# Cross-attention with residual, layer norm and quantised squared-ReLU gated feed-forward

A Trainium2 kernel in raw Bass, and a series of changes to it. Each change is traced through the code, then its result is given.

The kernel runs 16 tiles of 128 rows through a first layer norm, eight-head cross-attention with a residual, a second layer norm, and a feed-forward stage with ternary weights and rounded activations. PE does the transposes and matmuls into eight PSUM banks; ACT does exponentials, copies, ReLU and squares; DVE does maxima, statistics, residuals and quantiser scales; Pool does powers, the softmax normalisation, centring and rounding. Each engine has its own in-order stream, written as a prologue, a loop of paired tiles and an epilogue, with `step` for attention and `ff_step` for the feed-forward on ACT, DVE and PE. Most working buffers have two slots chosen by `u`, the parity of the tile. Order between engines comes from semaphores: a compute producer adds one on completion, a DMA adds 16, and most consumers wait for counts computed from the tile number `t`.

## The inputs

The reference program's inputs, by name, type and shape:

~~~text
x: float32 [2, 1024, 256]
ctx_768: float32 [2, 77, 192]
L0_xattn_Wq: float32 [256, 512]
L0_xattn_Wk: float32 [192, 512]
L0_xattn_Wv: float32 [192, 512]
L0_xattn_Wo: float32 [512, 256]
L0_xattn_bo: float32 [256]
L0_ffn_w_gate: float32 [1024, 256]
L0_ffn_w_up: float32 [1024, 256]
L0_ffn_w_down: float32 [256, 1024]
~~~

## The kernel

This version passes the check below.

~~~python
from contextlib import ExitStack
import concourse.bass as bass
from concourse import mybir
F32 = mybir.dt.float32
F32R = mybir.dt.float32r
F16 = mybir.dt.float16
BF16 = mybir.dt.bfloat16
ALU = mybir.AluOpType
ACT = mybir.ActivationFunctionType
AX_X = mybir.AxisListType.X
P = 128
B, S, D = 2, 1024, 256
CTX, DC = 77, 192
H, DH = 8, 64
INNER = H * DH
FF = 1024
PER_BATCH = S // P
TILES = B * PER_BATCH
KD = D // P
KC = 2
PC = DC // KC
HC = INNER // P
ROWS = H * CTX
HALF = ROWS // 2
PT = 5
PAD = PT * P
KF = FF // P
HF = FF // 2
LN_EPS = 1e-5
Q_EPS = 1e-5
SCALE = DH ** -0.5
QMAX = 127.0
F16_ZERO = 1536.0
MAGIC = float(2 ** 23 + 0x6600)
ROUND = float(3 * 2 ** 22)
XG = 4
NG = TILES // XG
WCH = 6
WC = 1024
WARM_UP = 9
def build(nc, x, ctx_t, wq_t, wk, wv, wo, bo, wg_t, wu_t, wd_t, out):
    with ExitStack() as stack:
        def sb(name, shape, dt=F32):
            return stack.enter_context(nc.sbuf_tensor(name, shape, dt))
        def sem(name):
            return stack.enter_context(nc.semaphore(name))
        x_sb = sb("x_sb", [P, TILES, D])
        xc_sb = sb("xc_sb", [P, TILES, D])
        ctx_sb = sb("ctx_sb", [PC, KC, B * CTX])
        wq_sb = sb("wq_sb", [P, HC, D])
        wk_sb = sb("wk_sb", [PC, KC, INNER])
        wv_sb = sb("wv_sb", [PC, KC, INNER])
        wo_sb = sb("wo_sb", [P, HC, D])
        bo_sb = sb("bo_sb", [1, D])
        w_sb = sb("w_sb", [P, WCH, WC])
        w_q = sb("w_q", [P, WCH, WC], BF16)
        ident = sb("ident", [P, P])
        ident16 = sb("ident16", [P, P], F16)
        ones = sb("ones", [P, P])
        bias_row = sb("bias_row", [1, P])
        minus_half = sb("minus_half", [P, TILES])
        kv_t = sb("kv_t", [P, HC, B * CTX])
        v_diag = sb("v_diag", [P, B, HC, 2 * P])
        a_hi = sb("a_hi", [P, B, KD, ROWS], F32R)
        a_lo = sb("a_lo", [P, B, KD, ROWS], F32R)
        bw_hi = sb("bw_hi", [P, B, PT, D], F32R)
        bw_lo = sb("bw_lo", [P, B, PT, D], F32R)
        xn_sb = sb("xn_sb", [P, 2, D])
        xt_hi = sb("xt_hi", [P, 2, KD, P], F32R)
        xt_lo = sb("xt_lo", [P, 2, KD, P], F32R)
        expd = sb("expd", [P, 2, ROWS])
        probs = sb("probs", [P, 2, PAD])
        pt_hi = sb("pt_hi", [P, PT, P], F32R)
        pt_lo = sb("pt_lo", [P, PT, P], F32R)
        neg_max = sb("neg_max", [P, 2, H])
        exp_sum = sb("exp_sum", [P, 2, H])
        inv_sum = sb("inv_sum", [P, 2, H])
        stats = sb("stats", [P, TILES, 6])
        mv = sb("mv", [P, TILES, 2])
        var_eps = sb("var_eps", [P, TILES])
        rstd = sb("rstd", [P, TILES])
        stats2 = sb("stats2", [P, 2, 6])
        mv2 = sb("mv2", [P, 2, 2])
        var_eps2 = sb("var_eps2", [P, TILES])
        rstd2 = sb("rstd2", [P, TILES])
        w_abs = sb("w_abs", [P, WC * 2])
        w_sum = sb("w_sum", [P, 4])
        w_mean = sb("w_mean", [P, 4])
        w_scale = sb("w_scale", [P, WCH])
        w_gain = sb("w_gain", [P, 1])
        w_tmp = sb("w_tmp", [P, 2])
        x_amax = sb("x_amax", [P, TILES])
        x_step = sb("x_step", [P, TILES])
        x_inv = sb("x_inv", [P, TILES])
        x_mul = sb("x_mul", [P, TILES])
        x_step2 = sb("x_step2", [P, TILES])
        h_unit = sb("h_unit", [P, TILES])
        x_rounded = sb("x_rounded", [P, 2, D])
        xq_t = sb("xq_t", [P, 2, KD, P], BF16)
        g_relu = sb("g_relu", [P, 2, HF])
        g_sq = sb("g_sq", [P, 2, HF])
        h_sb = sb("h_sb", [P, 2, FF])
        h_least = sb("h_least", [P, TILES])
        h_unit_down = sb("h_unit_down", [P, TILES])
        h_amax = sb("h_amax", [P, 2])
        h_step = sb("h_step", [P, 2])
        h_mul = sb("h_mul", [P, 2])
        y_unit = sb("y_unit", [P, TILES])
        h_rounded = sb("h_rounded", [P, 2, FF])
        hq_t = sb("hq_t", [P, 2, KF, P], BF16)
        bank = [stack.enter_context(nc.psum_tensor(f"bank{n}", [P, 512], F32)) for n in range(8)]
        xt_ps = bank[6][:, 0:KD * P].rearrange("p (k q) -> p k q", k=KD)
        pt_ps = (bank[4][:, 0:3 * P], bank[5][:, 0:2 * P])
        PT_CUT = (slice(0, 3), slice(3, PT))
        ht_ps = [bank[4 + u][:, :].bitcast(F16) for u in range(2)]
        xq_ps = bank[6][:, 0:P].bitcast(F16)
        x_in = [sem(f"x_in{g}") for g in range(NG)]
        kq_in, vo_in, w_in = sem("kq_in"), sem("vo_in"), [sem(f"w_in{n}") for n in range(3)]
        ident_set, consts_set = sem("ident_set"), sem("consts_set")
        k_done, k_copied = sem("k_done"), sem("k_copied")
        v_done, v_copied, v_zeroed = sem("v_done"), sem("v_copied"), sem("v_zeroed")
        a_done, a_hi_done, a_lo_done = sem("a_done"), sem("a_hi_done"), sem("a_lo_done")
        bw_done, bw_hi_done, bw_lo_done = sem("bw_done"), sem("bw_hi_done"), sem("bw_lo_done")
        stats_done, mv_done, ve_done = sem("stats_done"), sem("mv_done"), sem("ve_done")
        rstd_done, xn_done = sem("rstd_done"), sem("xn_done")
        w_abs_done, w_sum_done, w_scaled = sem("w_abs_done"), sem("w_sum_done"), sem("w_scaled")
        w_consts = sem("w_consts")
        w_rounded, w_clipped, w_quantised = sem("w_rounded"), sem("w_clipped"), sem("w_quantised")
        pool_waited, dve_waited = sem("pool_waited"), sem("dve_waited")
        xt_done, xt_hi_done, xt_lo_done = sem("xt_done"), sem("xt_hi_done"), sem("xt_lo_done")
        scores_done, max_done, exp_done = sem("scores_done"), sem("max_done"), sem("exp_done")
        inv_done, probs_done = sem("inv_done"), sem("probs_done")
        pt_done, pt_hi_done, pt_lo_done = sem("pt_done"), sem("pt_hi_done"), sem("pt_lo_done")
        attn_done, x1_done = sem("attn_done"), sem("x1_done")
        stats2_done, ve2_done = sem("stats2_done"), sem("ve2_done")
        agg2_done, rstd2_done = sem("agg2_done"), sem("rstd2_done")
        xc_done, xamax_done = sem("xc_done"), sem("xamax_done")
        xcoef, least_done = sem("xcoef"), sem("least_done")
        xr_done, xqt_done, xqt_copied = sem("xr_done"), sem("xqt_done"), sem("xqt_copied")
        gate_up_done = sem("gate_up_done")
        relu_done, square_done, h_done = sem("relu_done"), sem("square_done"), sem("h_done")
        hamax_done, hstep_done, hmul_done = sem("hamax_done"), sem("hstep_done"), sem("hmul_done")
        yunit_done = sem("yunit_done")
        hr_done, ht_done, ht_copied = sem("hr_done"), sem("ht_done"), sem("ht_copied")
        down_done, y_done, stored = sem("down_done"), sem("y_done"), sem("stored")
        block = stack.enter_context(nc.Block())
        x_view = x.rearrange("b (p i) d -> p i b d", p=P)
        out_view = out.rearrange("b (p i) d -> p i b d", p=P)
        IG = XG // B
        def a_place(g):
            c, n = divmod(g, 4)
            first = n % 2 + 4 * (n // 2)
            return c, bank[g], slice(first, first + 3, 2)
        AG = 4 * KD
        def v_place(c):
            return bank[4 + c // 2][:, (c % 2) * B * CTX:(c % 2 + 1) * B * CTX]
        BW_GROUPS = [(b, kt, min(2, PT - kt), bank[(7, 4, 5)[kt // 2]]) for b in range(B) for kt in range(0, PT, 2)]
        BG = len(BW_GROUPS) // B
        def after(t, n):
            return not isinstance(t, int) or t >= n
        def inside(t):
            return not isinstance(t, int) or 0 <= t < TILES
        @block.sync
        def _(sp):
            def load_x(g):
                for b in range(B):
                    sp.dma_start(x_sb[:, g * XG + b:(g + 1) * XG:B, :],
                                 x_view[:, g * IG:(g + 1) * IG, b, :]).then_inc(x_in[g], 16)
            sp.dma_start(wk_sb[:, :, :], wk.rearrange("(c p) n -> p c n", p=PC)).then_inc(kq_in, 16)
            sp.dma_start(wq_sb[:, :, :], wq_t.rearrange("(c p) n -> p c n", p=P)).then_inc(kq_in, 16)
            load_x(0)
            load_x(1)
            for n, w in enumerate((wg_t, wu_t, wd_t)):
                sp.dma_start(w_sb[:, 2 * n:2 * n + 2, :].rearrange("p c n -> p (c n)").rearrange(
                    "p (k m) -> p k m", m=w.shape[1]), w.rearrange("(k p) m -> p k m", p=P)).then_inc(w_in[n], 16)
            load_x(2)
            load_x(3)
            with sp.Fori(0, PER_BATCH) as i:
                sp.wait_ge(y_done, i * B + B)
                for b in range(B):
                    sp.dma_start(out_view[:, bass.ds(i, 1), b, :],
                                 x_sb[:, bass.ds(i * B + b, 1), :]).then_inc(stored, 16)
            sp.wait_ge(stored, 16 * TILES)
        @block.gpsimd
        def _(pool):
            pool.memset(ident[:, :], 0.0).then_inc(ident_set, 1)
            pool.memset(ident16[:, :], 0.0).then_inc(ident_set, 1)
            pool.wait_ge(ident_set, 2)
            for m in (ident, ident16):
                pool.affine_select(out=m[:, :], in_=m[:, :], compare_op=ALU.not_equal, fill=1.0, base=0,
                                   pattern=[[-1, P]], channel_multiplier=1).then_inc(ident_set, 1)
            pool.memset(minus_half[:, :], -0.5).then_inc(consts_set, 1)
            pool.memset(probs[:, :, ROWS:PAD], 0.0).then_inc(consts_set, 1)
            pool.memset(bias_row[:, :], 0.0).then_inc(consts_set, 1)
            pool.memset(ones[:, :], 1.0).then_inc(consts_set, 1)
            pool.memset(v_diag[:, :, :, :], 0.0).then_inc(v_zeroed, 1)
            pool.wait_ge(consts_set, 4)
            pool.memset(probs[:, :, ROWS:ROWS + 1], 1.0).then_inc(consts_set, 1)
            pool.memset(bias_row[:, ROWS % P:ROWS % P + 1], 1.0).then_inc(consts_set, 1)
            def invert_std(g):
                tiles = slice(g * XG, (g + 1) * XG)
                pool.wait_ge(ve_done, g + 1)
                pool.tensor_tensor(rstd[:, tiles], var_eps[:, tiles], minus_half[:, tiles],
                                   ALU.pow).then_inc(rstd_done, 1)
            def normalise(t, u):
                pool.wait_ge(inv_done, t + 1)
                if after(t, 2):
                    pool.wait_ge(pt_done, 2 * t - 2)
                pool.tensor_tensor(probs[:, u, 0:ROWS].rearrange("p (h j) -> p h j", h=H),
                                   expd[:, u, :].rearrange("p (h j) -> p h j", h=H),
                                   inv_sum[:, u, :].unsqueeze(2).to_broadcast([P, H, CTX]),
                                   ALU.mult).then_inc(probs_done, 1)
            def centre(t, u):
                one = bass.ds(t, 1)
                pool.wait_ge(agg2_done, t + 1)
                pool.sem_inc(pool_waited, 1)
                pool.tensor_tensor(xc_sb[:, one, :], x_sb[:, one, :],
                                   mv2[:, u, 0:1].unsqueeze(1).to_broadcast([P, 1, D]),
                                   ALU.subtract).then_inc(xc_done, 1)
            def invert_std2(half):
                tiles = slice(half * PER_BATCH, (half + 1) * PER_BATCH)
                pool.wait_ge(ve2_done, (half + 1) * PER_BATCH)
                pool.tensor_tensor(rstd2[:, tiles], var_eps2[:, tiles], minus_half[:, tiles],
                                   ALU.pow).then_inc(rstd2_done, 1)
            for g in range(NG - 1):
                invert_std(g)
            normalise(0, 0)
            normalise(1, 1)
            invert_std(NG - 1)
            with pool.Fori(1, PER_BATCH - 1) as pair:
                t = 2 * pair
                for u in range(2):
                    normalise(t + u, u)
                    centre(t + u - 2, u)
            invert_std2(0)
            for t in range(TILES - 2, TILES + 2):
                if t < TILES:
                    normalise(t, t % 2)
                centre(t - 2, t % 2)
            invert_std2(1)
            def round_h(t, u):
                pool.wait_ge(hmul_done, t + 1)
                if after(t, 2):
                    pool.wait_ge(ht_done, t - 1)
                pool.sem_inc(pool_waited, 1)
                pool.tensor_scalar(h_rounded[:, u, :], h_sb[:, u, :], h_mul[:, u:u + 1], MAGIC, ALU.mult,
                                   ALU.add).then_inc(hr_done, 1)
            round_h(0, 0)
            round_h(1, 1)
            with pool.Fori(1, PER_BATCH) as pair:
                round_h(2 * pair, 0)
                round_h(2 * pair + 1, 1)
        @block.scalar
        def _(act):
            act.dma_start(ctx_sb[:, :, :], ctx_t.rearrange("(c p) n -> p c n", p=PC)).then_inc(kq_in, 16)
            act.dma_start(wv_sb[:, :, :], wv.rearrange("(c p) n -> p c n", p=PC)).then_inc(vo_in, 16)
            act.dma_start(wo_sb[:, :, :], wo.rearrange("(c p) n -> p c n", p=P)).then_inc(vo_in, 16)
            act.dma_start(bo_sb[:, :], bo.rearrange("(a n) -> a n", a=1)).then_inc(vo_in, 16)
            def split_xt(t, u):
                act.wait_ge(xt_done, t + 1)
                act.activation(xt_hi[:, u, :, :], xt_ps, ACT.Copy).then_inc(xt_hi_done, 1)
            def split_pt(t):
                for n in range(2):
                    act.wait_ge(pt_done, 2 * t + n + 1)
                    act.activation(pt_hi[:, PT_CUT[n], :], pt_ps[n].rearrange("p (k q) -> p k q", q=P),
                                   ACT.Copy).then_inc(pt_hi_done, 1)
            def exps(t, u, part):
                if part == 0:
                    act.wait_ge(max_done, t + 1)
                    if after(t, 2):
                        act.wait_ge(probs_done, t - 1)
                for h in range(part * H // 2, (part + 1) * H // 2):
                    ps = bank[2 * u + h // (H // 2)]
                    col = (h % (H // 2)) * CTX
                    last = act.activation(expd[:, u, h * CTX:(h + 1) * CTX], ps[:, col:col + CTX], ACT.Exp,
                                          bias=neg_max[:, u, h:h + 1], accum_out=exp_sum[:, u, h:h + 1])
                if part == 1:
                    last.then_inc(exp_done, 1)
            def split_bw(b):
                for n in range(b * BG, (b + 1) * BG):
                    _, kt, count, ps = BW_GROUPS[n]
                    act.wait_ge(bw_done, n + 1)
                    act.activation(bw_hi[:, b, kt:kt + count, :],
                                   ps[:, 0:count * D].rearrange("p (k d) -> p k d", k=count),
                                   ACT.Copy).then_inc(bw_hi_done, 1)
            def sum_w(n):
                act.wait_ge(w_in[n], 16)
                if n:
                    act.wait_ge(w_abs_done, n)
                act.activation(w_abs[:, :], w_sb[:, 2 * n:2 * n + 2, :].rearrange("p c n -> p (c n)"),
                               ACT.Abs, accum_out=w_sum[:, n:n + 1]).then_inc(w_abs_done, 1)
            def round_w(n):
                act.activation(w_sb[:, bass.ds(n, 1), :], w_sb[:, bass.ds(n, 1), :], ACT.Identity,
                               bias=w_tmp[:, 1:2], scale=w_scale[:, bass.ds(n, 1)]).then_inc(w_rounded, 1)
            def step(t, u):
                split_pt(t)
                if inside(t + 2):
                    exps(t + 2, u, 0)
                if inside(t + 4):
                    split_xt(t + 4, u)
                if inside(t + 2):
                    exps(t + 2, u, 1)
            act.wait_ge(k_done, 1)
            act.activation(kv_t[:, 0:3, :], bank[6][:, 0:3 * B * CTX].rearrange("p (c n) -> p c n", c=3),
                           ACT.Copy).then_inc(k_copied, 1)
            act.activation(kv_t[:, 3, :], bank[7][:, 0:B * CTX], ACT.Copy).then_inc(k_copied, 1)
            for g in range(AG):
                c, ps, heads = a_place(g)
                act.wait_ge(a_done, g + 1)
                act.activation(a_hi[:, :, c, :].rearrange("p b (h j) -> p h b j", h=H)[:, heads],
                               ps[:, 0:2 * B * CTX].rearrange("p (h b j) -> p h b j", h=2, b=B),
                               ACT.Copy, scale=SCALE).then_inc(a_hi_done, 1)
            split_xt(0, 0)
            act.wait_ge(v_done, 1)
            act.wait_ge(v_zeroed, 1)
            for c in range(2):
                for e in range(2):
                    col = (2 * CTX - P) * c + e * CTX
                    act.activation(v_diag[e * DH:(e + 1) * DH, :, c, col:col + CTX],
                                   v_place(c)[e * DH:(e + 1) * DH, :].rearrange("p (b j) -> p b j", b=B),
                                   ACT.Copy).then_inc(v_copied, 1)
            split_xt(1, 1)
            split_xt(2, 0)
            exps(0, 0, 0)
            exps(0, 0, 1)
            split_bw(0)
            sum_w(0)
            split_xt(3, 1)
            exps(1, 1, 0)
            exps(1, 1, 1)
            split_bw(1)
            sum_w(1)
            step(0, 0)
            sum_w(2)
            step(1, 1)
            act.wait_ge(w_scaled, 1)
            round_w(0)
            with act.Fori(1, PER_BATCH - 2) as pair:
                step(2 * pair, 0)
                step(2 * pair + 1, 1)
                round_w(pair)
            def gate_relu(t, f):
                act.wait_ge(gate_up_done, 2 * t + f + 1)
                if after(t, 1):
                    act.wait_ge(square_done, 2 * t + f - 1)
                act.activation(g_relu[:, f, :], bank[2 * f][:, :], ACT.Relu).then_inc(relu_done, 1)
            def gate_square(t, f):
                act.wait_ge(relu_done, 2 * t + f + 1)
                if after(t, 1):
                    act.wait_ge(h_done, 2 * t + f - 1)
                act.activation(g_sq[:, f, :], g_relu[:, f, :], ACT.Square).then_inc(square_done, 1)
            def copy_ht(t, u):
                act.wait_ge(ht_done, t + 1)
                if after(t, 2):
                    act.wait_ge(down_done, t - 1)
                act.activation(hq_t[:, u, :, :].rearrange("p k q -> p (k q)"), ht_ps[u], ACT.Copy,
                               bias=-F16_ZERO).then_inc(ht_copied, 1)
            def copy_xqt(t, u):
                act.wait_ge(xqt_done, t + 1)
                if after(t, 2):
                    act.wait_ge(gate_up_done, 2 * t - 2)
                act.activation(xq_t[:, u, :, :].rearrange("p k q -> p (k q)"), xq_ps, ACT.Copy,
                               bias=-F16_ZERO).then_inc(xqt_copied, 1)
            def ff_step(t, u):
                if inside(t + 2):
                    gate_relu(t + 2, 0)
                    gate_square(t + 2, 0)
                if inside(t):
                    copy_ht(t, u)
                if inside(t + 2):
                    gate_relu(t + 2, 1)
                if inside(t + 3):
                    copy_xqt(t + 3, 1 - u)
                if inside(t + 2):
                    gate_square(t + 2, 1)
            for t in range(TILES - 4, TILES):
                step(t, t % 2)
                if t == TILES - 2:
                    ff_step(-3, 1)
            for t in range(-2, 2):
                ff_step(t, t % 2)
            with act.Fori(1, PER_BATCH - 2) as pair:
                ff_step(2 * pair, 0)
                ff_step(2 * pair + 1, 1)
            for t in range(TILES - 4, TILES):
                ff_step(t, t % 2)
        @block.vector
        def _(dve):
            def ln_stats(g):
                dve.wait_ge(x_in[g], 16 * B)
                for t in range(g * XG, (g + 1) * XG):
                    dve.bn_stats(stats[:, t, :], x_sb[:, t, :]).then_inc(stats_done, 1)
                for t in range(g * XG, (g + 1) * XG):
                    dve.wait_ge(stats_done, t + 1)
                    dve.bn_aggr(mv[:, t, :], stats[:, t, :]).then_inc(mv_done, 1)
                dve.wait_ge(mv_done, (g + 1) * XG)
                dve.tensor_scalar(var_eps[:, g * XG:(g + 1) * XG], mv[:, g * XG:(g + 1) * XG, 1], LN_EPS, None,
                                  ALU.add).then_inc(ve_done, 1)
            def normalise_x(t, u):
                one = bass.ds(t, 1)
                if after(t, 2):
                    dve.wait_ge(xt_done, t - 1)
                dve.tensor_scalar(xn_sb[:, u, :].unsqueeze(1), x_sb[:, one, :],
                                  mv[:, one, 0:1].rearrange("p a b -> p (a b)"), rstd[:, one],
                                  ALU.subtract, ALU.mult).then_inc(xn_done, 1)
            def split_xt(t, u):
                dve.wait_ge(xt_hi_done, t + 1)
                dve.tensor_tensor(xt_lo[:, u, :, :], xt_ps, xt_hi[:, u, :, :].bitcast(F32),
                                  ALU.subtract).then_inc(xt_lo_done, 1)
            def score_max(t, u):
                dve.wait_ge(scores_done, t + 1)
                if after(t, 2):
                    dve.wait_ge(exp_done, t - 1)
                for n in range(2):
                    last = dve.tensor_reduce(neg_max[:, u, n * H // 2:(n + 1) * H // 2],
                                             bank[2 * u + n][:, 0:HALF].rearrange("p (h j) -> p h j", j=CTX),
                                             AX_X, ALU.max, negate=True)
                last.then_inc(max_done, 1)
            def invert(t, u):
                dve.wait_ge(exp_done, t + 1)
                dve.reciprocal(inv_sum[:, u, :], exp_sum[:, u, :]).then_inc(inv_done, 1)
            def split_pt(t):
                for n in range(2):
                    dve.wait_ge(pt_hi_done, 2 * t + n + 1)
                    dve.tensor_tensor(pt_lo[:, PT_CUT[n], :], pt_ps[n].rearrange("p (k q) -> p k q", q=P),
                                      pt_hi[:, PT_CUT[n], :].bitcast(F32), ALU.subtract).then_inc(pt_lo_done, 1)
            def split_bw(b):
                for n in range(b * BG, (b + 1) * BG):
                    _, kt, count, ps = BW_GROUPS[n]
                    dve.wait_ge(bw_hi_done, n + 1)
                    dve.tensor_tensor(bw_lo[:, b, kt:kt + count, :].rearrange("p k d -> p (k d)"), ps[:, 0:count * D],
                                      bw_hi[:, b, kt:kt + count, :].rearrange("p k d -> p (k d)").bitcast(F32),
                                      ALU.subtract).then_inc(bw_lo_done, 1)
            def residual(t, u):
                one = bass.ds(t, 1)
                dve.wait_ge(attn_done, t + 1)
                dve.tensor_tensor(x_sb[:, one, :], x_sb[:, one, :], bank[7][:, 0:D].unsqueeze(1),
                                  ALU.add).then_inc(x1_done, 1)
            def residual_stats(t, u):
                dve.wait_ge(x1_done, t + 1)
                dve.sem_inc(dve_waited, 1)
                dve.bn_stats(stats2[:, u, :].unsqueeze(1), x_sb[:, bass.ds(t, 1), :]).then_inc(stats2_done, 1)
            def aggregate(t, u):
                dve.wait_ge(stats2_done, t + 1)
                if after(t, 2):
                    dve.wait_ge(xc_done, t - 1)
                dve.sem_inc(dve_waited, 1)
                dve.bn_aggr(mv2[:, u, :], stats2[:, u, :]).then_inc(agg2_done, 1)
            def add_eps(t, u):
                dve.wait_ge(agg2_done, t + 1)
                dve.tensor_scalar(var_eps2[:, bass.ds(t, 1)], mv2[:, u, 1:2], LN_EPS, None,
                                  ALU.add).then_inc(ve2_done, 1)
            def magnitude(t):
                one = bass.ds(t, 1)
                dve.wait_ge(xc_done, t + 1)
                dve.tensor_reduce(x_amax[:, one], xc_sb[:, one, :], AX_X, ALU.max,
                                  apply_absolute_value=True).then_inc(xamax_done, 1)
            def clip_w(n):
                one = bass.ds(n, 1)
                dve.wait_ge(w_rounded, n + 1)
                dve.tensor_scalar(w_q[:, one, :], w_sb[:, one, :], ROUND, 1.0, ALU.subtract,
                                  ALU.min).then_inc(w_clipped, 1)
            def clip_w_below(n):
                one = bass.ds(n, 1)
                dve.wait_ge(w_clipped, n + 1)
                dve.tensor_scalar(w_q[:, one, :], w_q[:, one, :], -1.0, None, ALU.max).then_inc(w_quantised, 1)
            def step(t, u):
                if inside(t + 1):
                    invert(t + 1, 1 - u)
                if after(t, 1):
                    residual(t - 1, 1 - u)
                if inside(t + 4):
                    normalise_x(t + 4, u)
                if inside(t):
                    split_pt(t)
                if after(t, 1):
                    residual_stats(t - 1, 1 - u)
                if after(t, 2):
                    magnitude(t - 2)
                if after(t, 1):
                    aggregate(t - 1, 1 - u)
                if inside(t) and inside(t + 3):
                    score_max(t + 3, 1 - u)
                if inside(t + 4):
                    split_xt(t + 4, u)
                if not inside(t):
                    score_max(t + 3, 1 - u)
                if after(t, 1):
                    add_eps(t - 1, 1 - u)
            def quantiser_x(half):
                tiles = slice(half * PER_BATCH, (half + 1) * PER_BATCH)
                base = 8 * half
                dve.wait_ge(xamax_done, (half + 1) * PER_BATCH)
                dve.wait_ge(rstd2_done, half + 1)
                dve.tensor_tensor(x_step[:, tiles], x_amax[:, tiles], rstd2[:, tiles], ALU.mult).then_inc(xcoef, 1)
                dve.wait_ge(xcoef, base + 1)
                dve.tensor_scalar(x_step[:, tiles], x_step[:, tiles], Q_EPS, None, ALU.max).then_inc(xcoef, 1)
                dve.wait_ge(xcoef, base + 2)
                dve.reciprocal(x_inv[:, tiles], x_step[:, tiles]).then_inc(xcoef, 1)
                dve.tensor_tensor(x_step2[:, tiles], x_step[:, tiles], x_step[:, tiles], ALU.mult).then_inc(xcoef, 1)
                dve.wait_ge(xcoef, base + 4)
                dve.scalar_tensor_tensor(x_mul[:, tiles], x_inv[:, tiles], QMAX, rstd2[:, tiles], ALU.mult,
                                         ALU.mult).then_inc(xcoef, 1)
                dve.scalar_tensor_tensor(h_unit[:, tiles], x_step2[:, tiles], w_gain[:, 0:1], x_step[:, tiles],
                                         ALU.mult, ALU.mult).then_inc(xcoef, 1)
                dve.wait_ge(xcoef, base + 6)
                dve.reciprocal(x_inv[:, tiles], h_unit[:, tiles]).then_inc(xcoef, 1)
                dve.tensor_scalar(h_unit_down[:, tiles], h_unit[:, tiles], w_mean[:, 2:3], None,
                                  ALU.mult).then_inc(xcoef, 1)
                dve.wait_ge(xcoef, base + 8)
                dve.tensor_scalar(h_least[:, tiles], x_inv[:, tiles], Q_EPS, None, ALU.mult).then_inc(least_done, 1)
                dve.wait_ge(least_done, half + 1)
            ln_stats(0)
            dve.wait_ge(rstd_done, 1)
            normalise_x(0, 0)
            for g in range(AG):
                c, ps, heads = a_place(g)
                hi, lo = (m[:, :, c, :].rearrange("p b (h j) -> p b h j", h=H)[:, :, heads] for m in (a_hi, a_lo))
                dve.wait_ge(a_hi_done, g + 1)
                for b in range(B):
                    last = dve.scalar_tensor_tensor(
                        lo[:, b], ps[:, 0:2 * B * CTX].rearrange("p (h b j) -> p b h j", h=2, b=B)[:, b],
                        SCALE, hi[:, b].bitcast(F32), ALU.mult, ALU.subtract)
                last.then_inc(a_lo_done, 1)
            split_xt(0, 0)
            dve.wait_ge(v_done, 1)
            dve.wait_ge(v_zeroed, 1)
            for c in range(2, HC):
                for e in range(2):
                    col = (2 * CTX - P) * c + e * CTX
                    dve.tensor_copy(v_diag[e * DH:(e + 1) * DH, :, c, col:col + CTX],
                                    v_place(c)[e * DH:(e + 1) * DH, :].rearrange("p (b j) -> p b j", b=B)
                                    ).then_inc(v_copied, 1)
            step(-3, 1)
            step(-2, 0)
            split_bw(0)
            ln_stats(1)
            step(-1, 1)
            split_bw(1)
            ln_stats(2)
            dve.wait_ge(rstd_done, 2)
            step(0, 0)
            ln_stats(3)
            step(1, 1)
            dve.wait_ge(w_sum_done, 1)
            dve.tensor_scalar(w_mean[:, 0:3], bank[6][:, 0:3], 1.0 / (FF * D), Q_EPS, ALU.mult,
                              ALU.max).then_inc(w_consts, 1)
            dve.memset(w_tmp[:, 1:2], ROUND).then_inc(w_consts, 1)
            dve.wait_ge(w_consts, 2)
            dve.reciprocal(w_scale[:, 0:WCH:2], w_mean[:, 0:3]).then_inc(w_consts, 1)
            dve.reciprocal(w_scale[:, 1:WCH:2], w_mean[:, 0:3]).then_inc(w_consts, 1)
            dve.tensor_scalar(w_tmp[:, 0:1], w_mean[:, 0:1], w_mean[:, 0:1], QMAX ** -3, ALU.mult,
                              ALU.mult).then_inc(w_consts, 1)
            dve.wait_ge(w_consts, 5)
            dve.tensor_scalar(w_gain[:, 0:1], w_tmp[:, 0:1], w_mean[:, 1:2], None, ALU.mult).then_inc(w_scaled, 1)
            dve.wait_ge(rstd_done, NG)
            with dve.Fori(1, PER_BATCH - 2) as pair:
                step(2 * pair, 0)
                clip_w(pair - 1)
                step(2 * pair + 1, 1)
                clip_w_below(pair - 1)
            def round_x(t, u):
                one = bass.ds(t, 1)
                if after(t, 2):
                    dve.wait_ge(xqt_done, t - 1)
                dve.tensor_scalar(x_rounded[:, u, :].unsqueeze(1), xc_sb[:, one, :], x_mul[:, one], MAGIC, ALU.mult,
                                  ALU.add).then_inc(xr_done, 1)
            def gated(t, u, f):
                dve.wait_ge(square_done, 2 * t + f + 1)
                if f == 0 and after(t, 2):
                    dve.wait_ge(hr_done, t - 1)
                dve.tensor_tensor(h_sb[:, u, f * HF:(f + 1) * HF], bank[2 * f + 1][:, :], g_sq[:, f, :],
                                  ALU.mult).then_inc(h_done, 1)
            def magnitude_h(t, u):
                dve.wait_ge(h_done, 2 * t + 2)
                dve.tensor_reduce(h_amax[:, u:u + 1], h_sb[:, u, :], AX_X, ALU.max,
                                  apply_absolute_value=True).then_inc(hamax_done, 1)
            def step_h(t, u):
                dve.wait_ge(hamax_done, t + 1)
                dve.tensor_scalar(h_step[:, u:u + 1], h_amax[:, u:u + 1], h_least[:, bass.ds(t, 1)], 1.0 / QMAX,
                                  ALU.max, ALU.mult).then_inc(hstep_done, 1)
            def invert_step_h(t, u):
                dve.wait_ge(hstep_done, t + 1)
                if after(t, 2):
                    dve.wait_ge(hr_done, t - 1)
                dve.reciprocal(h_mul[:, u:u + 1], h_step[:, u:u + 1]).then_inc(hmul_done, 1)
            def unit_y(t, u):
                dve.tensor_scalar(y_unit[:, bass.ds(t, 1)], h_step[:, u:u + 1], h_unit_down[:, bass.ds(t, 1)], None,
                                  ALU.mult).then_inc(yunit_done, 1)
            def finish(t, u):
                one = bass.ds(t, 1)
                dve.wait_ge(yunit_done, t + 1)
                dve.wait_ge(down_done, t + 1)
                dve.scalar_tensor_tensor(x_sb[:, one, :], bank[7][:, 0:D].unsqueeze(1), y_unit[:, one],
                                         x_sb[:, one, :], ALU.mult, ALU.add).then_inc(y_done, 1)
            def ff_step(t, u):
                if inside(t + 1) and after(t, -1):
                    gated(t + 1, 1 - u, 1)
                if after(t, 2):
                    finish(t - 2, u)
                if inside(t + 1) and after(t, -1):
                    magnitude_h(t + 1, 1 - u)
                if inside(t + 4):
                    round_x(t + 4, u)
                if inside(t + 1) and after(t, -1):
                    step_h(t + 1, 1 - u)
                    invert_step_h(t + 1, 1 - u)
                    unit_y(t + 1, 1 - u)
                if inside(t + 2):
                    gated(t + 2, u, 0)
            for t in range(TILES - 4, TILES):
                step(t, t % 2)
                if t == TILES - 4:
                    clip_w(WCH - 1)
                    clip_w_below(WCH - 1)
                if t == TILES - 3:
                    quantiser_x(0)
                    round_x(0, 0)
                if t == TILES - 2:
                    ff_step(-3, 1)
            last_u = (TILES - 1) % 2
            residual(TILES - 1, last_u)
            residual_stats(TILES - 1, last_u)
            magnitude(TILES - 2)
            aggregate(TILES - 1, last_u)
            add_eps(TILES - 1, last_u)
            ff_step(-2, 0)
            magnitude(TILES - 1)
            quantiser_x(1)
            for t in range(-1, 2):
                ff_step(t, t % 2)
            with dve.Fori(1, PER_BATCH - 2) as pair:
                ff_step(2 * pair, 0)
                ff_step(2 * pair + 1, 1)
            for t in range(TILES - 4, TILES):
                ff_step(t, t % 2)
            for t in range(TILES - 2, TILES):
                finish(t, t % 2)
        @block.tensor
        def _(pe):
            W2 = B * CTX
            def project(w, places, done):
                for c in range(HC):
                    for k in range(KC):
                        last = pe.matmul(places[c], w[:, k, c * P:(c + 1) * P], ctx_sb[:, k, :],
                                         start=(k == 0), stop=(k == KC - 1))
                last.then_inc(done, 1)
            def project_values(b):
                for n in range(b * BG, (b + 1) * BG):
                    _, first, count, ps = BW_GROUPS[n]
                    if n >= BG:
                        pe.wait_ge(bw_lo_done, n - BG + 1)
                    for kt in range(first, first + count):
                        o = ps[:, (kt - first) * D:(kt - first + 1) * D]
                        chunks = [c for c in (kt - 1, kt) if 0 <= c < HC]
                        for c in chunks:
                            last = pe.matmul(o, v_diag[:, b, c, (kt - c) * P:(kt - c + 1) * P], wo_sb[:, c, :],
                                             start=(c == chunks[0]), stop=(c == chunks[-1] and kt < PT - 1))
                        if kt == PT - 1:
                            last = pe.matmul(o, bias_row[:, :], bo_sb[:, :], start=False, stop=True)
                    last.then_inc(bw_done, 1)
            def transpose_x(t, u):
                pe.wait_ge(xn_done, t + 1)
                if after(t, 1):
                    pe.wait_ge(xt_lo_done, t)
                for k in range(KD):
                    last = pe.transpose(xt_ps[:, k, :], xn_sb[:, u, k * P:(k + 1) * P], ident[:, :])
                last.then_inc(xt_done, 1)
            def scores(t, u):
                pe.wait_ge(xt_lo_done, t + 1)
                if after(t, 2):
                    pe.wait_ge(exp_done, t - 1)
                n = 0
                for left, rights in ((xt_hi, (a_hi, a_lo)), (xt_lo, (a_hi,))):
                    for k in range(KD):
                        for right in rights:
                            for s in range(2):
                                last = pe.matmul(bank[2 * u + s][:, 0:HALF], left[:, u, k, :],
                                                 right[:, u, k, s * HALF:(s + 1) * HALF],
                                                 start=(n == 0), stop=(n == 5))
                            n += 1
                last.then_inc(scores_done, 1)
            def transpose_p(t, u):
                pe.wait_ge(probs_done, t + 1)
                if after(t, 1):
                    pe.wait_ge(pt_lo_done, 2 * t)
                for n in range(2):
                    for k in range(PT_CUT[n].start, PT_CUT[n].stop):
                        q = (k - PT_CUT[n].start) * P
                        last = pe.transpose(pt_ps[n][:, q:q + P], probs[:, u, k * P:(k + 1) * P], ident[:, :])
                    last.then_inc(pt_done, 1)
            def attend(t, u):
                pe.wait_ge(pt_lo_done, 2 * t + 2)
                if after(t, 1):
                    pe.wait_ge(x1_done, t)
                n = 0
                for left, rights in ((pt_hi, (bw_hi, bw_lo)), (pt_lo, (bw_hi,))):
                    for k in range(PT):
                        for right in rights:
                            last = pe.matmul(bank[7][:, 0:D], left[:, k, :], right[:, u, k, :],
                                             start=(n == 0), stop=(n == 3 * PT - 1))
                            n += 1
                last.then_inc(attn_done, 1)
            def step(t, u):
                transpose_p(t, u)
                if inside(t + 3):
                    scores(t + 3, 1 - u)
                if inside(t + 4):
                    transpose_x(t + 4, u)
                attend(t, u)
            pe.wait_ge(ident_set, 4)
            for _ in range(WARM_UP):
                pe.matmul(bank[0][:, 0:P], ident[:, :], ident[:, :], start=True, stop=True)
            pe.wait_ge(kq_in, 48)
            project(wk_sb, [bank[6][:, c * W2:(c + 1) * W2] for c in range(3)] + [bank[7][:, 0:W2]], k_done)
            pe.wait_ge(k_copied, 2)
            for g in range(AG):
                c, ps, heads = a_place(g)
                for n, h in enumerate(range(heads.start, heads.stop, heads.step)):
                    rows = slice((h % 2) * DH, (h % 2 + 1) * DH)
                    last = pe.matmul(ps[:, n * W2:(n + 1) * W2], wq_sb[rows, h // 2, c * P:(c + 1) * P],
                                     kv_t[rows, h // 2, :], start=True, stop=True)
                last.then_inc(a_done, 1)
            pe.wait_ge(a_lo_done, 6)
            pe.wait_ge(vo_in, 48)
            project(wv_sb, [v_place(c) for c in range(HC)], v_done)
            pe.wait_ge(a_lo_done, AG)
            transpose_x(0, 0)
            transpose_x(1, 1)
            scores(0, 0)
            transpose_x(2, 0)
            scores(1, 1)
            pe.wait_ge(v_copied, 2 * HC)
            pe.wait_ge(consts_set, 6)
            project_values(0)
            transpose_x(3, 1)
            scores(2, 0)
            project_values(1)
            pe.wait_ge(bw_lo_done, 2 * BG)
            step(0, 0)
            step(1, 1)
            pe.wait_ge(w_abs_done, 3)
            pe.wait_ge(xt_lo_done, 6)
            pe.matmul(bank[6][:, 0:3], ones[:, :], w_sum[:, 0:3], start=True, stop=True).then_inc(w_sum_done, 1)
            pe.wait_ge(w_consts, 1)
            with pe.Fori(1, PER_BATCH - 2) as pair:
                step(2 * pair, 0)
                step(2 * pair + 1, 1)
            def transpose_xq(t, u):
                pe.wait_ge(xr_done, t + 1)
                if after(t, 1):
                    pe.wait_ge(xqt_copied, t)
                for k in range(KD):
                    half_words = x_rounded[:, u, k * P:(k + 1) * P].bitcast(F16)[:, 0:2 * P:2]
                    last = pe.transpose(xq_ps[:, k * P:(k + 1) * P], half_words, ident16[:, :])
                last.then_inc(xqt_done, 1)
            def gate_up(t, u, f):
                if f == 0:
                    pe.wait_ge(xqt_copied, t + 1)
                if after(t, 1):
                    pe.wait_ge(h_done, 2 * t + f - 1)
                for m in range(2):
                    for k in range(KD):
                        last = pe.matmul(bank[2 * f + m][:, :], xq_t[:, u, k, :],
                                         w_q[:, 2 * m + k, f * HF:(f + 1) * HF],
                                         start=(k == 0), stop=(k == KD - 1))
                last.then_inc(gate_up_done, 1)
            def transpose_h(t, u):
                pe.wait_ge(hr_done, t + 1)
                if after(t, 2):
                    pe.wait_ge(ht_copied, t - 1)
                for k in range(KF):
                    half_words = h_rounded[:, u, k * P:(k + 1) * P].bitcast(F16)[:, 0:2 * P:2]
                    last = pe.transpose(ht_ps[u][:, k * P:(k + 1) * P], half_words, ident16[:, :])
                last.then_inc(ht_done, 1)
            def down(t, u):
                pe.wait_ge(ht_copied, t + 1)
                if after(t, 1):
                    pe.wait_ge(y_done, t)
                for k in range(KF):
                    rhs = w_q[:, 4 + k // 4, (k % 4) * D:(k % 4 + 1) * D]
                    last = pe.matmul(bank[7][:, 0:D], hq_t[:, u, k, :], rhs, start=(k == 0), stop=(k == KF - 1))
                last.then_inc(down_done, 1)
            def ff_step(t, u):
                if inside(t + 2):
                    gate_up(t + 2, u, 0)
                if inside(t):
                    transpose_h(t, u)
                if inside(t + 2):
                    gate_up(t + 2, u, 1)
                if inside(t + 3):
                    transpose_xq(t + 3, 1 - u)
                if after(t, 1):
                    down(t - 1, 1 - u)
            for t in range(TILES - 4, TILES):
                step(t, t % 2)
                if t == TILES - 2:
                    pe.wait_ge(xt_lo_done, TILES)
                    ff_step(-3, 1)
            pe.wait_ge(exp_done, TILES)
            pe.wait_ge(w_quantised, WCH)
            ff_step(-2, 0)
            ff_step(-1, 1)
            pe.wait_ge(pt_lo_done, 2 * TILES)
            pe.wait_ge(x1_done, TILES)
            for t in range(2):
                ff_step(t, t)
            with pe.Fori(1, PER_BATCH - 2) as pair:
                ff_step(2 * pair, 0)
                ff_step(2 * pair + 1, 1)
            for t in range(TILES - 4, TILES):
                ff_step(t, t % 2)
            down(TILES - 1, (TILES - 1) % 2)
def kernel(x, ctx_768, L0_xattn_Wq, L0_xattn_Wk, L0_xattn_Wv, L0_xattn_Wo, L0_xattn_bo,
           L0_ffn_w_gate, L0_ffn_w_up, L0_ffn_w_down):
    import numpy as np
    import concourse.bacc as bacc
    from concourse.bass_utils import run_bass_kernel_spmd
    ctx = np.asarray(ctx_768)
    arrays = {
        "x": np.asarray(x),
        "ctx_t": ctx.transpose(2, 0, 1).reshape(DC, B * CTX),
        "wq_t": np.asarray(L0_xattn_Wq).T,
        "wk": np.asarray(L0_xattn_Wk),
        "wv": np.asarray(L0_xattn_Wv),
        "wo": np.asarray(L0_xattn_Wo),
        "bo": np.asarray(L0_xattn_bo),
        "wg_t": np.asarray(L0_ffn_w_gate).T,
        "wu_t": np.asarray(L0_ffn_w_up).T,
        "wd_t": np.asarray(L0_ffn_w_down).T,
    }
    arrays = {k: np.ascontiguousarray(a) for k, a in arrays.items()}
    nc = bacc.Bacc("TRN2", target_bir_lowering=False, num_devices=1)
    ins = [nc.dram_tensor(k, a.shape, F32, kind="ExternalInput").ap() for k, a in arrays.items()]
    out = nc.dram_tensor("out", (B, S, D), F32, kind="ExternalOutput").ap()
    build(nc, *ins, out)
    return run_bass_kernel_spmd(nc, [arrays], core_ids=[0]).results[0]["out"]
~~~

## The check

Each version is built for the chip and then run in the instruction-level simulator with its race detector on. The run must end, and the outputs must be finite and agree with the reference within bounds. A version can fail by a data race (a PSUM bank conflict among them), a semaphore race, a deadlock, NaN or inf, wrong values, a read of memory that it has not written, or a refusal by the build. The simulator fills memory that was never written with NaN and refuses most reads of bytes that still belong to an earlier tile.

## Change 1, to the kernel above

~~~diff
--- before.py
+++ after.py
@@ -264,18 +264,16 @@
                     act.wait_ge(pt_done, 2 * t + n + 1)
                     act.activation(pt_hi[:, PT_CUT[n], :], pt_ps[n].rearrange("p (k q) -> p k q", q=P),
                                    ACT.Copy).then_inc(pt_hi_done, 1)
-            def exps(t, u, part):
-                if part == 0:
-                    act.wait_ge(max_done, t + 1)
-                    if after(t, 2):
-                        act.wait_ge(probs_done, t - 1)
-                for h in range(part * H // 2, (part + 1) * H // 2):
+            def exps(t, u):
+                act.wait_ge(max_done, t + 1)
+                if after(t, 2):
+                    act.wait_ge(probs_done, t - 1)
+                for h in range(H):
                     ps = bank[2 * u + h // (H // 2)]
                     col = (h % (H // 2)) * CTX
                     last = act.activation(expd[:, u, h * CTX:(h + 1) * CTX], ps[:, col:col + CTX], ACT.Exp,
                                           bias=neg_max[:, u, h:h + 1], accum_out=exp_sum[:, u, h:h + 1])
-                if part == 1:
-                    last.then_inc(exp_done, 1)
+                last.then_inc(exp_done, 1)
             def split_bw(b):
                 for n in range(b * BG, (b + 1) * BG):
                     _, kt, count, ps = BW_GROUPS[n]
@@ -294,12 +292,10 @@
                                bias=w_tmp[:, 1:2], scale=w_scale[:, bass.ds(n, 1)]).then_inc(w_rounded, 1)
             def step(t, u):
                 split_pt(t)
-                if inside(t + 2):
-                    exps(t + 2, u, 0)
                 if inside(t + 4):
                     split_xt(t + 4, u)
                 if inside(t + 2):
-                    exps(t + 2, u, 1)
+                    exps(t + 2, u)
             act.wait_ge(k_done, 1)
             act.activation(kv_t[:, 0:3, :], bank[6][:, 0:3 * B * CTX].rearrange("p (c n) -> p c n", c=3),
                            ACT.Copy).then_inc(k_copied, 1)
@@ -321,13 +317,11 @@
                                    ACT.Copy).then_inc(v_copied, 1)
             split_xt(1, 1)
             split_xt(2, 0)
-            exps(0, 0, 0)
-            exps(0, 0, 1)
+            exps(0, 0)
             split_bw(0)
             sum_w(0)
             split_xt(3, 1)
-            exps(1, 1, 0)
-            exps(1, 1, 1)
+            exps(1, 1)
             split_bw(1)
             sum_w(1)
             step(0, 0)
@@ -364,10 +358,10 @@
             def ff_step(t, u):
                 if inside(t + 2):
                     gate_relu(t + 2, 0)
-                    gate_square(t + 2, 0)
                 if inside(t):
                     copy_ht(t, u)
                 if inside(t + 2):
+                    gate_square(t + 2, 0)
                     gate_relu(t + 2, 1)
                 if inside(t + 3):
                     copy_xqt(t + 3, 1 - u)
@@ -444,7 +438,6 @@
                 dve.wait_ge(stats2_done, t + 1)
                 if after(t, 2):
                     dve.wait_ge(xc_done, t - 1)
-                dve.sem_inc(dve_waited, 1)
                 dve.bn_aggr(mv2[:, u, :], stats2[:, u, :]).then_inc(agg2_done, 1)
             def add_eps(t, u):
                 dve.wait_ge(agg2_done, t + 1)
@@ -465,25 +458,23 @@
                 dve.wait_ge(w_clipped, n + 1)
                 dve.tensor_scalar(w_q[:, one, :], w_q[:, one, :], -1.0, None, ALU.max).then_inc(w_quantised, 1)
             def step(t, u):
+                if inside(t + 4):
+                    normalise_x(t + 4, u)
                 if inside(t + 1):
                     invert(t + 1, 1 - u)
+                if inside(t):
+                    split_pt(t)
                 if after(t, 1):
                     residual(t - 1, 1 - u)
                 if inside(t + 4):
-                    normalise_x(t + 4, u)
-                if inside(t):
-                    split_pt(t)
+                    split_xt(t + 4, u)
                 if after(t, 1):
                     residual_stats(t - 1, 1 - u)
                 if after(t, 2):
                     magnitude(t - 2)
                 if after(t, 1):
                     aggregate(t - 1, 1 - u)
-                if inside(t) and inside(t + 3):
-                    score_max(t + 3, 1 - u)
-                if inside(t + 4):
-                    split_xt(t + 4, u)
-                if not inside(t):
+                if inside(t + 3):
                     score_max(t + 3, 1 - u)
                 if after(t, 1):
                     add_eps(t - 1, 1 - u)
@@ -596,18 +587,19 @@
             def ff_step(t, u):
                 if inside(t + 1) and after(t, -1):
                     gated(t + 1, 1 - u, 1)
+                    magnitude_h(t + 1, 1 - u)
                 if after(t, 2):
                     finish(t - 2, u)
                 if inside(t + 1) and after(t, -1):
-                    magnitude_h(t + 1, 1 - u)
+                    step_h(t + 1, 1 - u)
                 if inside(t + 4):
                     round_x(t + 4, u)
                 if inside(t + 1) and after(t, -1):
-                    step_h(t + 1, 1 - u)
                     invert_step_h(t + 1, 1 - u)
-                    unit_y(t + 1, 1 - u)
                 if inside(t + 2):
                     gated(t + 2, u, 0)
+                if inside(t + 1) and after(t, -1):
+                    unit_y(t + 1, 1 - u)
             for t in range(TILES - 4, TILES):
                 step(t, t % 2)
                 if t == TILES - 4:
@@ -703,10 +695,10 @@
                 last.then_inc(attn_done, 1)
             def step(t, u):
                 transpose_p(t, u)
+                if inside(t + 4):
+                    transpose_x(t + 4, u)
                 if inside(t + 3):
                     scores(t + 3, 1 - u)
-                if inside(t + 4):
-                    transpose_x(t + 4, u)
                 attend(t, u)
             pe.wait_ge(ident_set, 4)
             for _ in range(WARM_UP):
~~~

The change reorders calls inside the ACT, DVE and PE `step` functions and the ACT and DVE `ff_step` functions, merges the two parts of `exps`, and drops the `dve_waited` increment from `aggregate`. Two things are to be checked: whether the waits among `exps`, `score_max`, `scores`, `split_xt` and `transpose_x` form no cycle, and whether `stats2_done` and `xc_done` alone order `bn_aggr` on `stats2` and `mv2`.

In steady step `t`, `normalise_x(t + 4, u)` waits for `xt_done` t+3, from PE step t-2. It releases `transpose_x(t + 4, u)`, then ACT's and DVE's `split_xt`. Ahead of these stand the tile-`t` probability calls, fed by `inv_done` t+1 from DVE step t-1, and `residual`, fed by `attn_done` t from PE step t-1. `scores(t + 3, 1 - u)` needs `xt_lo_done` t+4 and `exp_done` t+2; `exps(t + 2, u)` needs `max_done` t+3 and `probs_done` t+1. `score_max(t + 3, 1 - u)` needs `scores_done` t+4, from that `scores` call, and `exp_done` t+2. Every count comes from an earlier step or an earlier call, so no cycle closes.

For tile `t`, `stats2_done` t+1 means its `bn_stats` has landed. `mv2[:, u, :]` was last read by `centre(t - 2)`, closed by `xc_done` t-1, and by `add_eps(t - 2)`, ahead of tile `t`'s `bn_stats` on a queue the Trainium skill ("PSUM — Partial Sum Buffer") calls strict FIFO.

In `ff_step`, `magnitude_h`, `step_h`, `invert_step_h`, `unit_y` keep their order. `gate_square(t + 2, 0)` now follows `copy_ht(t, u)`, whose chain starts at `hmul_done` t+1 in DVE's previous step.

Verdict: it passes the check.

Result: the version passed the check.

## Change 2, on top of change 1

~~~diff
--- before.py
+++ after.py
@@ -213,7 +213,7 @@
             def centre(t, u):
                 one = bass.ds(t, 1)
                 pool.wait_ge(agg2_done, t + 1)
-                pool.sem_inc(pool_waited, 1)
+                pool.wait_ge(rstd_done, NG)
                 pool.tensor_tensor(xc_sb[:, one, :], x_sb[:, one, :],
                                    mv2[:, u, 0:1].unsqueeze(1).to_broadcast([P, 1, D]),
                                    ALU.subtract).then_inc(xc_done, 1)
~~~

In `centre`, the Pool queue's increment of `pool_waited` is replaced by a wait for `rstd_done` to reach `NG`. Two things are to be checked: whether `invert_std(NG - 1)` can always bring `rstd_done` to `NG` without depending on a `centre` call, and whether the subtract stays behind the writes of `mv2` and `x_sb` with no increment between its waits and itself.

`NG` is 16 // 4 = 4, and each `invert_std(g)` adds one to `rstd_done`. Pool issues three in `for g in range(NG - 1):`, then `normalise(0, 0)`, `normalise(1, 1)` and `invert_std(NG - 1)`, all ahead of the loop that holds the first `centre`. The fourth waits for `ve_done` 4, which `ln_stats(3)` supplies after DVE's `step(0, 0)` and after `x_in[3]` reaches 32. With `t` = 0 that step skips `magnitude` and `aggregate`, the two DVE calls that wait on `xc_done`. The fourth increment therefore needs no `centre`, and every later wait finds 4.

The subtract reads one tile of `x_sb` and `mv2[:, u, 0:1]`. `residual` writes the tile and raises `x1_done`; `bn_stats` waits for `x1_done` t+1, `bn_aggr` waits for `stats2_done` t+1, and its completion raises `agg2_done`. So `pool.wait_ge(agg2_done, t + 1)` covers both writes. The two waits stand directly before the subtract in one stream, and both must pass first. The next writer of that `mv2` slot, tile t+2's `bn_aggr`, waits for `xc_done` t+1.

Verdict: it passes the check.

Result: the version passed the check.

## Change 3, to the kernel above

~~~diff
--- before.py
+++ after.py
@@ -596,10 +596,11 @@
             def ff_step(t, u):
                 if inside(t + 1) and after(t, -1):
                     gated(t + 1, 1 - u, 1)
+                    magnitude_h(t + 1, 1 - u)
                 if after(t, 2):
                     finish(t - 2, u)
                 if inside(t + 1) and after(t, -1):
-                    magnitude_h(t + 1, 1 - u)
+                    step_h(t + 1, 1 - u)
                 if inside(t + 4):
                     round_x(t + 4, u)
                 if inside(t + 1) and after(t, -1):
~~~

In the DVE `ff_step`, `magnitude_h` moves ahead of `finish`, and a `step_h` call is added before `round_x` while the call after `round_x` stays. Two things are to be checked: whether `magnitude_h` reads `h_sb` only after both halves from `gated` have landed, and whether `hstep_done` reaching `t + 1` means that every earlier write of `h_step[:, u:u + 1]` has finished when `invert_step_h` reads it.

`h_done` is raised only by `gated`: tile `t` gets `f` = 0 in `ff_step` t-2 and `f` = 1 in `ff_step` t-1. When `magnitude_h` of tile `t` is issued, exactly 2t+2 `gated` calls stand ahead of it, so `dve.wait_ge(h_done, 2 * t + 2)` passes only with both halves landed. This place holds.

In `ff_step(-1, 1)` the block before `round_x` calls `step_h(0, 0)`, which waits for `hamax_done` 1 and writes `h_step[:, 0:1]`. `round_x(3, 1)` waits only for `xqt_done` 2. The block after it calls `step_h(0, 0)` again: `hamax_done` is already 1, and the same column is written with no wait on `hstep_done`. The waits reach back to `magnitude_h` and no further, so two writes of `h_step` are unordered: a data race.

`hstep_done` also rises twice per tile, so tile 1's wait for 2 is met by tile 0's pair. That read is issued behind the repeated write, which is met first. Both writes compute equal values, so this collision alone changes no byte on a chip; it breaks the check's ordering rule.

Verdict: it fails with a data race.

Result: the version failed with a data race.

~~~text
RaceCondition: Single-core race (core 0)
WRITE(h_step) without proper synchronization with prior op WRITE(h_step) which is DVE instruction #297, but this WRITE is only synchronized with DVE instructions through #296.
Prior Instruction I-1134 : DVE TensorScalarPtr wait:S[hamax_done]>=1 out=[dt.float32@h_step_set:[[2, 128], [1, 1]]] in=[dt.float32@h_amax_set:[[2, 128], [1, 1]], dt.float32@h_least_set:[[16, 128], [1, 1]], 0.007874015748031496] op0=AluOpType.max reverse0=False op1=AluOpType.mult reverse1=False apply_transpose=False is_tensor_scalar_addr=False is_scalar_tensor_tensor=False is_tensor_tensor_scan=False negate_second_output=False  update:S[hstep_done]++1
[cut]
~~~
